# A change to a kernel

A Trainium2 kernel in raw Bass. Each change is traced through the code before it is run; then its result is given, and at the end why.

## The inputs

The reference program's inputs, by name, type and shape:

~~~text
L0_attn_x: float32 [2, 2048, 256]
L0_attn_W_attn: float32 [256, 768]
L0_attn_b_attn: float32 [768]
L0_attn_W_proj: float32 [256, 256]
L0_attn_b_proj: float32 [256]
L0_attn_omega: float32 [16, 128]
L0_ffn_Wg: float32 [4, 256]
L0_ffn_bg: float32 [4]
L0_ffn_Wi: float32 [1024, 256]
L0_ffn_Wo: float32 [256, 1024]
L0_ffn_A: float32 [4, 4, 256]
L0_ffn_B: float32 [4, 1024, 4]
L0_c: float32 [2, 256]
L0_wmod: float32 [256, 1536]
~~~

## The kernel

This version passes the check below. Parts that the changes do not touch are left out, as marked.

~~~python
from contextlib import ExitStack
import concourse.bass as bass
from concourse import mybir
P = 128
B, SEQ, C = 2, 2048, 256
H, DH, M = 16, 16, 128
F, E, R = 1024, 4, 4
T = 512
NT = T // P
KT = C // P
FT = F // P
NB = B * SEQ // T
BLOCKS_PER_ROW = SEQ // T
PAIRS = H // 2
GROUP = 4
GROUPS = H // GROUP
VA = P // GROUP
PAIR_ROWS = 2 * DH
XROWS = 3 * PAIR_ROWS + 4
LORA = E * R
LROWS = 96
LOGIT_ROW = 96
# ... lines 23 to 36 left out
        self.sem, self.per = sem, per
    def at(self, n, c):
        return n * self.per + c
def wait(eng, signal, n, c):
    eng.wait_ge(signal.sem, signal.at(n, c))
def build(nc, x, w_attn, b_attn, w_proj, b_proj, omega, wg, bg, wi, wo, lora_a, lora_b, cond, wmod,
          consts, norm_rows, out, parts_out, norms_out):
    ctx = ExitStack()
    with ctx:
        def sb(name, shape, dt=F32):
            return ctx.enter_context(nc.sbuf_tensor(name, shape, dt))
        def sig(name, per=0):
            return Signal(ctx.enter_context(nc.semaphore(name)), per)
# ... lines 50 to 55 left out
        wa_r, wa_l = sb("wa_r", [P, KT, 3 * C], F32R), sb("wa_l", [P, KT, 3 * C], F32R)
        wi_r, wi_l = sb("wi_r", [P, KT, F], F32R), sb("wi_l", [P, KT, F], F32R)
        wo_r, wo_l = sb("wo_r", [P, FT, C], F32R), sb("wo_l", [P, FT, C], F32R)
        wp_ga = sb("wp_ga", [P, B, KT, C])
        low_t = sb("low_t", [P, KT, P])
        lora_w = sb("lora_w", [LROWS, F], F32R)
# ... lines 62 to 65 left out
        v_bias = sb("v_bias", [P, C])
        bg_row = sb("bg_row", [P, E])
        neg_half, neg_one, eps = (sb(name, [P, NT]) for name in ("neg_half", "neg_one", "eps"))
        mod1 = sb("mod1", [P, B, 2 * KT])
        mod2 = sb("mod2", [P, B, 2 * C + 2 * KT])
        mod1_now = sb("mod1_now", [P, 2 * KT])
        mod2_now = sb("mod2_now", [P, 2 * C])
        mod2_cols = sb("mod2_cols", [P, 2 * KT])
        gb_now, bpg_now = (mod2_now[:, k * C:(k + 1) * C] for k in range(2))
        cT, sT = sb("cT", [P, KT, B]), sb("sT", [P, KT, B])
        tok = sb("tok", [P, NT, C])
        xr = sb("xr", [P, NT, C])
# ... lines 78 to 86 left out
        phkT = sb("phkT", [P, 2, 2, T])
        am_phk = sb("am_phk", [P, 3, GROUP, T])
        am = am_phk[:, 0]
# ... lines 90 to 94 left out
        tg = sb("tg", [P, 2, 2 * C])
        low1, low2 = norm_r[0:LROWS], norm_l[0:LROWS]
        mk1, mk2 = sb("mk1", [P, NT, LROWS]), sb("mk2", [P, NT, LROWS])
# ... lines 98 to 102 left out
        g, rho = phq[:, 1], am[:, 3]
        yT = phkT[:, 0]
        y = tg[:].rearrange("p b (t c) -> p (b t) c", t=2)
        g_r, g_l, low = qk_r[:, 0:3], qk_l[:, 0:3], qk_r[0:LROWS, 3]
        r2, lg = am[:, 0:2], am[:, 2]
        h_f = am_phk[:, 1, 0:2]
        flat = lambda ap: ap.rearrange("p a t -> p (a t)")
        wmod_raw = [[flat(phq[:, 0])[:, 2 * k * C:2 * (k + 1) * C] for k in range(KT)],
                    [flat(phq[:, 1])[:, 4 * k * C:4 * (k + 1) * C] for k in range(KT)]]
        wa_raw = [flat(phkT[:, k])[:, 0:3 * C] for k in range(KT)]
        wi_raw = [flat(am_phk[:, 2, 2 * k:2 * k + 2]) for k in range(2)]
# ... lines 114 to 120 stand in the diff
        s_rep = tg[:].rearrange("p b n -> p (b n)")[:, 0:KT * B * P].rearrange("p (k b m) -> p k b m", k=KT, b=B)
        def bank(name):
            return ctx.enter_context(nc.psum_tensor(name, [P, 512], F32))
        ring = [bank(f"ring{i}") for i in range(4)]
        pa = [bank("pa0"), bank("pa1")]
# ... lines 126 to 132 stand in the diff
        ld_mod = [sig("ld_mod0"), sig("ld_mod1")]
        ld_attn, ld_late, ld_low = sig("ld_attn"), sig("ld_late"), sig("ld_low")
        om_parts, om_moved = sig("om_parts"), sig("om_moved")
# ... lines 136 to 141 stand in the diff
        hT_ps, hT_r, hT_parts = sig("hT_ps", 2), sig("hT_r", 4), sig("hT_parts", 2)
        qk_ps, qk_full, sq_ready = sig("qk_ps", 4), sig("qk_full", 4), sig("sq_ready", 4)
        qk_split = sig("qk_split", 4)
        norm_mm, norm_full, norm_split = sig("norm_mm", 1), sig("norm_full", 1), sig("norm_split", 1)
        qk_out = [sig("q_out", 2 * 16), sig("k_out", 2 * 16)]
        norm_out, moved = sig("norm_out", 2 * 16), sig("moved", 10 * 16)
        v_ps, v_done = sig("v_ps", 2), sig("v_done", 2)
        proj_ps, exp_done = sig("proj_ps", PAIRS * TILES), sig("exp_done", PAIRS * TILES)
        a_ps, am_done = sig("a_ps", H), sig("am_done", H)
        prod_ps, d_ps = sig("prod_ps", GROUPS), sig("d_ps", GROUPS)
        copied = [sig("copied0", GROUPS), sig("copied1", GROUPS)]
        s_step, read_ps = sig("s_step", (NT + 1) * GROUPS), sig("read_ps", GROUPS)
        oT_added, o_ps, y_step = sig("oT_added", GROUPS), sig("o_ps", GROUPS), sig("y_step", 3 * GROUPS)
        mod2_set, mod1_set, mod2c_set = sig("mod2_set", 1), sig("mod1_set", 1), sig("mod2c_set", 1)
        yT_ps, yT_done, prj_ps = sig("yT_ps", 2), sig("yT_done", 2), sig("prj_ps", 2)
        xr_loaded, xr_biased, x2_step = sig("xr_loaded", 16), sig("xr_biased", 1), sig("x2_step", 2)
        ln2_vec, ln2_pool = sig("ln2_vec", 8), sig("ln2_pool", 4)
        h2n_ready = [sig("h2n_vec", 2), sig("h2n_act", 2)]
# ... lines 160 to 170 stand in the diff
        out_rows = out.rearrange("b (n t p) c -> (b n) p t c", p=P, t=NT)
        def block_rows(rows, n):
            return rows[n] if isinstance(n, int) else rows[bass.ds(n, 1)].rearrange("o p t c -> p (o t) c")
        def over_tiles(row, k):
            return row.rearrange("p (o w) -> p o w", o=1).broadcast_to([P, k, row.shape[1]])
# ... lines 176 to 179 left out
        def _(sp):
            def move(dst, src):
                return sp.dma_start(dst.bitcast(F32), src.bitcast(F32))
            def load(signal, *pairs):
                for dst, src in pairs:
                    sp.dma_start(dst, src, allow_slow_non_contiguous=True).then_inc(signal.sem, 16)
# ... lines 186 to 189 left out
            for half, w in enumerate((slice(0, 2 * C), slice(2 * C, 6 * C))):
                load(ld_mod[half], *((wmod_raw[half][k], wmod[k * P:(k + 1) * P, w]) for k in range(KT)))
            load(ld_attn, (om_f, omega), (nrow_f, norm_rows),
                 (wa_raw[0], w_attn[0:P, :]), (wa_raw[1], w_attn[P:C, :]),
                 (qk_bias[:], b_attn[0:2 * C].rearrange("(j p) -> p j", p=P)),
                 (v_bias[:], row_bc(b_attn[2 * C:3 * C], C)), (bp_row, row_bc(b_proj, C)),
                 (bg_row[:], row_bc(bg, E)))
            late = [(wi_raw[k].rearrange("p (t d) -> p t d", t=FT // 2),
                     wi.rearrange("(k t p) d -> k p t d", k=2, p=P)[k]) for k in range(2)]
            late += [(wo_raw[k], wo[k * P:(k + 1) * P, :]) for k in range(KT)]
            late += [(wp, w_proj.rearrange("(k p) n -> p k n", p=P))]
            late += [(lora_raw[:, :, e, :], lora_b[e].rearrange("(t p) r -> p t r", p=P)) for e in range(E)]
            assert len(late) == LATE_LOADS
            for dst, src in late:
                sp.dma_start(dst, src).then_inc(ld_late.sem, 16)
# ... lines 205 to 211 left out
            for a in range(2):
                for k, part in enumerate((om_r, om_l, om_r)):
                    row = k * PAIR_ROWS + a * DH
                    move(omega_x[row:row + DH, a * M:(a + 1) * M], part[:]).then_inc(om_moved.sem, 16)
# ... lines 216 to 218 left out
            def front_moves(n):
                def out(kind):
                    tiles = slice(2 * kind, 2 * kind + 2)
                    wait(sp, qk_split, n, 2 * kind + 2)
                    for part, src in enumerate((qk_r, qk_l)):
                        sp.dma_start(parts_out[part, tiles].rearrange("j p t -> p j t"),
                                     src[:, tiles, :].bitcast(F32)).then_inc(qk_out[kind].sem, 16)
                def back(kind):
                    wait(sp, qk_out[kind], n, 32)
                    for k, part in enumerate((0, 0, 1)):
                        src = parts_out[part, 2 * kind:2 * kind + 2].rearrange("j (i r) t -> r (j i) t", r=PAIR_ROWS)
                        sp.dma_start(xq[k * PAIR_ROWS:(k + 1) * PAIR_ROWS, kind].bitcast(F32),
                                     src).then_inc(moved.sem, 16)
# ... lines 232 to 234 left out
                wait(sp, norm_split, n, 1)
                for part, src in enumerate((norm_r, norm_l)):
                    sp.dma_start(norms_out[part], src[:].bitcast(F32)).then_inc(norm_out.sem, 16)
                back(1)
                wait(sp, norm_out, n, 32)
                for part in range(2):
                    row = 3 * PAIR_ROWS + 2 * part
                    for a in range(2):
                        src = norms_out[part].rearrange("(j r) t -> r j t", r=VA)[a * GROUP:(a + 1) * GROUP]
                        sp.dma_start(xq[row + a:row + a + 1].rearrange("o k (f i) t -> o (k f) i t", f=2).bitcast(F32),
                                     src.rearrange("i j t -> j i t").rearrange("(o j) i t -> o j i t", o=1))\
                            .then_inc(moved.sem, 16)
            def ffn_stores(n):
                dst = block_rows(out_rows, n)
                for b in range(2):
                    wait(sp, fin, n, b + 1)
# ... lines 251 to 262 left out
        def _(pe):
# ... lines 264 to 267 left out
            def setup_mods(step):
                pe.wait_ge(ld_mod[step].sem, 16 * KT)
                pe.wait_ge(set_silu.sem, 4)
                for m, which in enumerate((1, 0, 4, 3)):
                    if m // 2 != step:
                        continue
                    for half in range(KT):
                        col = (m * KT + half) * B
                        for k in range(KT):
                            mm = pe.matmul(pa[0][:, col:col + B],
                                      wmod_raw[step][k][:, (which - 2 * step) * C + half * P:][:, 0:P],
                                      sT[:, k, :], start=k == 0, stop=k == KT - 1)
                mm.then_inc(mods_ps.sem, 1)
            def setup_gates():
                for which, dst in ((2, pb[0]), (5, pb[1])):
                    for b in range(B):
                        for k in range(KT):
                            mm = pe.matmul(dst[:, b * C:(b + 1) * C], s_rep[:, k, b, :],
                                           wmod_raw[1][k][:, (which - 2) * C:(which - 1) * C],
                                           start=k == 0, stop=k == KT - 1)
                mm.then_inc(gates_ps.sem, 1)
            def transpose1(n):
                wait(pe, hn_ready, n, NT)
                for k in range(KT):
                    for t in range(NT):
                        mm = pe.transpose(ring[k][:, t * P:(t + 1) * P], tok[:, t, k * P:(k + 1) * P], ident)
# ... lines 294 to 303 left out
            def norms(n):
                wait(pe, sq_ready, n, 4)
                for j in range(4):
                    mm = pe.matmul(ring[0][j * VA:(j + 1) * VA, :], headsum, qk_sq[:, j, :], start=True, stop=True)
                mm.then_inc(norm_mm.sem, 1)
            def values(n):
                for t in range(NT):
                    dst = pb[t // 2][:, t % 2 * C:(t % 2 + 1) * C]
                    tt = slice(t * P, (t + 1) * P)
                    for k in range(KT):
                        mm = split3(dst, h_r[:, k, tt], h_l[:, k, tt],
                                    wa_r[:, k, 2 * C:3 * C], wa_l[:, k, 2 * C:3 * C], k == 0, k == KT - 1)
                    if t % 2:
                        mm.then_inc(v_ps.sem, 1)
            def setup_late():
                pe.wait_ge(ld_late.sem, 16 * LATE_LOADS)
                wait(pe, norm_split, 0, 1)
                for k in range(KT):
                    for half in range(2):
                        for t in range(4):
                            mm = pe.transpose(ring[2 * k + half][:, t * P:(t + 1) * P],
# ... lines 325 to 331 stand in the diff
                            f = (2 * q + t) * P
                            mm = pe.transpose((*pa, *pb)[q][:, (t * KT + k) * P:(t * KT + k + 1) * P],
                                              wo_raw[k][:, f:f + P], ident)
                    mm.then_inc(late_pe.sem, 1)
                pe.wait_ge(ld_low.sem, 16 * 4)
                pe.wait_ge(late_vec.sem, 1)
                for k in range(KT):
                    mm = pe.transpose(ring[0][:, k * P:(k + 1) * P], low_raw[:, k * P:(k + 1) * P], ident)
# ... lines 340 to 342 left out
                for half, src in enumerate((mk1, mk2)):
                    for t in range(4):
                        mm = pe.transpose(ring[1 + half][0:LROWS, t * P:(t + 1) * P], src[:, t, :], ident)
# ... lines 346 to 367 left out
            def scores(n, q, a):
# ... lines 369 to 376 left out
                for c in range(NT):
                    tt = slice(c * P, (c + 1) * P)
                    mm = pe.matmul(score_bank(q, a)[:, tt], phkT[:, q % 2, a, tt], phq[:, q // 2 % 2, 2 * (q % 2) + a, tt],
                                   start=True, stop=True)
                mm.then_inc(a_ps.sem, 1)
            def products(n, gr):
# ... lines 383 to 388 left out
                for j in range(GROUP):
                    rows = slice(j * VA, (j + 1) * VA)
                    for c in range(NT):
                        both = am_phk[:, 0:2 + gr % 2:1 + gr % 2, j, c * P:(c + 1) * P]
                        mm = pe.matmul(prod[rows, c], v_ones[:, c, GROUP * gr + j, :], both, start=True, stop=True)
# ... lines 394 to 400 left out
            def state_reads(n, gr):
                wait(pe, s_step, n, (NT + 1) * (gr + 1))
                for j in range(GROUP):
                    rows = slice(j * VA, (j + 1) * VA)
                    for c in range(NT):
                        mm = pe.matmul(prod[rows, c, 1, :], s_sb[:, c, rows], phq[:, gr % 2, j, c * P:(c + 1) * P],
# ... lines 407 to 452 left out
            def y_transpose(n):
                wait(pe, y_step, n, 3 * GROUPS)
                for k in range(KT):
                    for t in range(NT):
                        mm = pe.transpose(ring[k][:, t * P:(t + 1) * P], y[:, t, k * P:(k + 1) * P], ident)
                    mm.then_inc(yT_ps.sem, 1)
            def projection(n, front_next):
# ... lines 460 to 462 left out
                row = n // BLOCKS_PER_ROW
                for t in range(NT):
                    dst = pa[t // 2][:, t % 2 * C:(t % 2 + 1) * C]
                    for k in range(KT):
                        w = wp_ga[:, row, k, :] if isinstance(n, int) else \
                            wp_ga[:, bass.ds(row, 1), k, :].rearrange("p o c -> p (o c)")
                        mm = pe.matmul(dst, yT[:, k, t * P:(t + 1) * P], w, start=k == 0, stop=k == KT - 1)
# ... lines 470 to 481 stand in the diff
                    wait(pe, h2n_ready[t // 2], n, t % 2 + 1)
                    for k, dst in enumerate((ring[3], ring[1])):
                        mm = pe.transpose(dst[:, t * P:(t + 1) * P], tok[:, t, k * P:(k + 1) * P], ident)
                        if t == NT - 1:
                            mm.then_inc(h2_ps.sem, 1)
                for k in range(KT):
                    wait(pe, h2_full[k], n, 1)
                    mm = pe.matmul(ring[2][:], low_t[:, k, :], h_f[:, k, :], start=k == 0, stop=k == KT - 1)
# ... lines 490 to 497 stand in the diff
                rows = slice(LOGIT_ROW, LOGIT_ROW + E)
# ... lines 499 to 506 stand in the diff
                    for t in range(NT):
                        mm = pe.transpose(dst[0:LROWS, t * P:(t + 1) * P], src[:, t, :], ident)
                    mm.then_inc(mask_ps.sem, 1)
            def ratio(n):
                for t in range(NT):
                    mm = pe.transpose(pa[1][:, t * P:(t + 1) * P], r2[:, 0, t * P:(t + 1) * P], ident)
                mm.then_inc(rho_ps.sem, 1)
            def experts(n, front_next):
                tile = 0
                for f in range(FT + 3):
                    if f < FT:
                        if f == 0:
                            wait(pe, low_masked, n, 1)
                        w = slice(f * P, (f + 1) * P)
                        pe.matmul(z_bank[f % 4][:], lora_w[:, w], low1, start=False,
# ... lines 522 to 525 left out
                    if 4 <= f + 2 < FT:
                        base(n, f + 2)
                    if 1 <= f <= FT:
                        if f == 1:
                            wait(pe, low_masked, n, 2)
                        wait(pe, r1_done, n, f)
                        w = slice((f - 1) * P, f * P)
                        pe.matmul(z_bank[(f - 1) % 4][:], lora_w[:, w], low2, start=False, stop=True,
                                  skip_group_check=True).then_inc(z2_ps.sem, 1)
                    if front_next:
                        if f == 1:
                            wait(pe, v_done, n + 1, 2)
                        for _ in range(AHEAD.get(f, 0)):
                            features(n + 1, tile // TILES, [tile % TILES])
                            tile += 1
                    if f >= 3:
# ... lines 542 to 548 stand in the diff
                                        wo_r[:, k, :], wo_l[:, k, :], k == 0 and t % 2 == 0, k == FT - 1, True)
                        mm.then_inc(wo_mm.sem, 1)
            pe.wait_ge(ld_const.sem, 16)
            transpose1(0)
            setup_mods(0)
# ... lines 554 to 558 left out
            values(0)
            wait(pe, qk_split, 0, 4)
            setup_mods(1)
            wait(pe, v_done, 0, 2)
            setup_gates()
            setup_late()
# ... lines 565 to 570 stand in the diff
            pe.wait_ge(wp_done.sem, B)
            def after_attend(n, front_next):
                if front_next:
                    qk(n + 1, 2, [1])
                y_transpose(n)
# ... lines 576 to 590 left out
        def _(act):
            def setup():
# ... lines 593 to 595 left out
                act.activation(qk_bias[:], qk_bias[:], ACT.Copy, scale=Q_SCALE).then_inc(set_act.sem, 1)
            def front_hT(n):
                wait(act, mod1_set, n, 1)
                for k in range(KT):
                    wait(act, hT_ps, n, k + 1)
                    for dst in (h_f, h_r):
                        act.activation(dst[:, k, :], ring[k][:], ACT.Identity, bias=mod1_now[:, KT + k:KT + k + 1],
# ... lines 603 to 609 left out
            def front_norm(n):
                wait(act, norm_mm, n, 1)
                act.activation(norm_r[:], ring[0][:], ACT.Copy).then_inc(norm_full.sem, 1)
            def setup_late():
                for q in range(4):
                    act.wait_ge(late_pe.sem, q + 1)
                    w = slice(q % 2 * T, (q % 2 + 1) * T)
                    act.activation(wi_r[:, q // 2, w], ring[q][:], ACT.Copy).then_inc(late_act.sem, 1)
                for q in range(4):
                    act.wait_ge(late_pe.sem, 5 + q)
                    act.activation(wo_r[:, 2 * q:2 * q + 2, :].rearrange("p t c -> p (t c)"), (*pa, *pb)[q][:],
                                   ACT.Copy).then_inc(late_act.sem, 1)
                act.wait_ge(late_pe.sem, 9)
                act.activation(low_t[:].rearrange("p k m -> p (k m)"), ring[0][:, 0:KT * P],
                               ACT.Copy).then_inc(late_act.sem, 1)
                for half in range(2):
                    act.wait_ge(late_pe.sem, 10 + half)
                    act.activation(lora_w[:, half * T:(half + 1) * T], ring[1 + half][0:LROWS, :],
                                   ACT.Copy).then_inc(late_act.sem, 1)
            def features(n, q, tiles):
                for k in tiles:
# ... lines 631 to 633 left out
                    if k >= 4:
                        c = 2 * (k - 4) * P
                        dst = am_phk[:, 1 + slot, 2 * (q % 2):2 * (q % 2) + 2, c:c + 2 * P]\
                            .rearrange("p a (c m) -> p c a m", c=2)
                        src = proj_bank(tile)[:].rearrange("p (c a m) -> p c a m", c=2, a=2)
                    else:
                        dst = (phq[:, slot, 2 * (q % 2) + k // 2, :], phkT[:, q % 2, k // 2, :])[k % 2]
                        src = proj_bank(tile)[:]
                    act.activation(dst, src, ACT.Exp).then_inc(exp_done.sem, 1)
            def attend(n, front_next):
                features(n, 2, range(TILES))
                for gr in range(GROUPS):
# ... lines 646 to 649 left out
                    act.activation(prod_sb[:, 0:2].rearrange("p c k m -> p (c k m)"), pb[0],
                                   ACT.Copy).then_inc(copied[0].sem, 1)
# ... lines 652 to 657 left out
            def y_copy(n):
                for k in range(KT):
                    wait(act, yT_ps, n, k + 1)
                    act.activation(yT[:, k, :], ring[k][:], ACT.Copy).then_inc(yT_done.sem, 1)
            def ffn(n, front_next):
# ... lines 663 to 667 left out
                wait(act, h2_ps, n, 1)
                act.activation(h_f[:, 0, :], ring[3][:], ACT.Identity, bias=mod2_cols[:, KT:KT + 1],
                               scale=mod2_cols[:, 0:1]).then_inc(h2_full[0].sem, 1)
                for k in range(KT):
                    wait(act, h2_full[k], n, 1)
# ... lines 673 to 678 stand in the diff
                for f in range(FT + 3):
# ... lines 680 to 690 stand in the diff
            setup()
            act.wait_ge(set_act.sem, 2)
            front_hT(0)
            for j in range(4):
                front_qk(0, j)
# ... lines 696 to 715 left out
        def _(dve):
            def chain(signal):
                count = [0]
                def step(ins):
                    count[0] += 1
                    ins.then_inc(signal.sem, 1)
                    dve.wait_ge(signal.sem, count[0])
                return step
# ... lines 724 to 728 left out
            def setup_silu():
                step = chain(set_silu)
                c_col, s_col = (ap[:].rearrange("p k b -> p (k b)") for ap in (cT, sT))
                dve.wait_ge(set_act.sem, 1)
                step(dve.tensor_scalar(ex[:, 0, 0:KT * B], s_col, 1.0, None, ALU.add))
                step(dve.reciprocal(exo[:, 0, 0:KT * B], ex[:, 0, 0:KT * B]))
                step(dve.tensor_tensor(s_col, c_col, exo[:, 0, 0:KT * B], ALU.mult))
                step(dve.tensor_copy(s_rep.rearrange("p k b m -> p (k b) m"),
                                     last_bc(sT[:].rearrange("p k (b o) -> p (k b) o", o=1), P)))
            def setup_attention():
# ... lines 739 to 741 left out
                qk, v = slice(0, 2 * C), slice(2 * C, 3 * C)
                for k in range(KT):
                    dve.tensor_scalar(wa_r[:, k, qk], wa_raw[k][:, qk], Q_SCALE, None, ALU.mult).then_inc(set_wa.sem, 1)
                    dve.tensor_copy(wa_r[:, k, v], wa_raw[k][:, v]).then_inc(set_wa.sem, 1)
                dve.wait_ge(om_parts.sem, 2)
                dve.tensor_tensor(om_l[:], om_f, om_r[:].bitcast(F32), ALU.subtract).then_inc(om_parts.sem, 1)
                dve.wait_ge(set_wa.sem, 2 * KT)
                for k in range(KT):
                    dve.scalar_tensor_tensor(wa_l[:, k, qk], wa_raw[k][:, qk], Q_SCALE, wa_r[:, k, qk].bitcast(F32),
                                             ALU.mult, ALU.subtract).then_inc(set_wa.sem, 1)
                    dve.tensor_tensor(wa_l[:, k, v], wa_raw[k][:, v], wa_r[:, k, v].bitcast(F32),
                                      ALU.subtract).then_inc(set_wa.sem, 1)
            mod_step = chain(set_mod)
            def setup_mods(step):
                dve.wait_ge(mods_ps.sem, step + 1)
                mods = pa[0][:, 0:8 * B].rearrange("p (m b) -> p b m", b=B)[:, :, 4 * step:4 * step + 4]
                dst = (mod1, mod2)[step][:, :, (0, 2 * C)[step]:]
                mod_step(dve.tensor_scalar(dst[:, :, 0:KT], mods[:, :, 0:KT], 1.0, None, ALU.add))
                mod_step(dve.tensor_copy(dst[:, :, KT:2 * KT], mods[:, :, KT:2 * KT]))
# ... lines 761 to 778 stand in the diff
                    mod[:, bass.ds(row, 1), :].rearrange("p o c -> p (o c)")
            def normalize_apply(n, src, pool, ready):
                wait(dve, pool, n, 3)
                for t in range(NT if src is tok else 2):
                    dve.tensor_scalar(tok[:, t, :], src[:, t, :], mv[:, t, 0:1], rstd[:, t:t + 1],
                                      ALU.subtract, ALU.mult).then_inc(ready.sem, 1)
# ... lines 785 to 796 left out
            def h2_copy(n):
                wait(dve, h2_ps, n, 2)
                dve.tensor_scalar(h_f[:, 1, :], ring[1][:], mod2_cols[:, 1:2], mod2_cols[:, KT + 1:KT + 2],
                                  ALU.mult, ALU.add).then_inc(h2_full[1].sem, 1)
            def split_h(n, rounded, per, parts):
                for k in range(KT):
                    wait(dve, rounded, n, per * (k + 1))
                    dve.tensor_tensor(h_l[:, k, :], h_f[:, k, :], h_r[:, k, :].bitcast(F32),
                                      ALU.subtract).then_inc(parts.sem, 1)
            def split_qk(n, j):
                wait(dve, sq_ready, n, j + 1)
                dve.scalar_tensor_tensor(qk_l[:, j, :], qk_bank[j][:], qk_bias[:, j:j + 1],
                                         qk_r[:, j, :].bitcast(F32), ALU.add, ALU.subtract).then_inc(qk_split.sem, 1)
            def split_norm(n):
                wait(dve, norm_full, n, 1)
                dve.tensor_tensor(norm_l[:], ring[0][:], norm_r[:].bitcast(F32),
                                  ALU.subtract).then_inc(norm_split.sem, 1)
            def values(n):
                for b in range(2):
                    wait(dve, v_ps, n, b + 1)
                    dve.tensor_tensor(v_ones[:, 2 * b:2 * b + 2, :, 0:DH],
                                      pb[b].rearrange("p (t h d) -> p t h d", t=2, d=DH),
# ... lines 819 to 828 stand in the diff
                    dve.tensor_tensor(wi_l[:, q // 2, w], ring[q][:], wi_r[:, q // 2, w].bitcast(F32),
                                      ALU.subtract).then_inc(late_vec.sem, 1)
                for q in range(4):
                    dve.wait_ge(late_act.sem, 5 + q)
                    two = slice(2 * q, 2 * q + 2)
                    dve.tensor_tensor(wo_l[:, two, :].rearrange("p t c -> p (t c)"), (*pa, *pb)[q][:],
                                      wo_r[:, two, :].rearrange("p t c -> p (t c)").bitcast(F32),
                                      ALU.subtract).then_inc(late_vec.sem, 1)
                for half in range(2):
                    dve.wait_ge(late_act.sem, 10 + half)
# ... lines 839 to 844 stand in the diff
                                  score_bank(q, a)[:].rearrange("p (c t) -> p c t", c=NT),
                                  over_tiles(causal, NT), ALU.min).then_inc(am_done.sem, 1)
            def advance_state(n, gr):
                fresh = (n % BLOCKS_PER_ROW + BLOCKS_PER_ROW - 1) // BLOCKS_PER_ROW
                start = state[:, fresh, gr, :] if isinstance(n, int) else \
# ... lines 850 to 853 left out
                for c in range(NT):
                    wait(dve, s_step, n, c0 + c + 1)
                    after = s_sb[:, c + 1, :] if c + 1 < NT else state[:, 1, gr, :]
                    dve.tensor_tensor(after, s_sb[:, c, :], prod[:, c, 1, :], ALU.add).then_inc(s_step.sem, 1)
            def add_reads(n, gr):
                wait(dve, read_ps, n, gr + 1)
                dve.tensor_tensor(oT_sb[:], prod_sb[:, :, 0, :], prod[:, :, 1, :], ALU.add).then_inc(oT_added.sem, 1)
            def divide(n, gr):
# ... lines 862 to 865 left out
                dve.tensor_scalar(den[:], o[:, :, :, DH], EPS_DEN, None, ALU.add).then_inc(y_step.sem, 1)
# ... lines 867 to 869 left out
                dve.tensor_tensor(y[:, :, gr * GROUP * DH:(gr + 1) * GROUP * DH]
                                  .rearrange("p c (j d) -> p c j d", j=GROUP), o[:, :, :, 0:DH],
                                  rden[:].rearrange("p c (j o) -> p c j o", o=1).broadcast_to([P, NT, GROUP, DH]),
                                  ALU.mult).then_inc(y_step.sem, 1)
# ... lines 874 to 903 left out
            def residual(n):
                wait(dve, xr_biased, n, 1)
                for b in range(2):
                    wait(dve, prj_ps, n, b + 1)
                    two = xr[:, 2 * b:2 * b + 2, :].rearrange("p t c -> p (t c)")
                    dve.tensor_tensor(two, pa[b][:], two, ALU.add).then_inc(x2_step.sem, 1)
# ... lines 910 to 913 left out
                dve.tensor_copy(mod2_cols[:], row_of(mod2, n)[:, 2 * C:]).then_inc(mod2c_set.sem, 1)
                for t in range(NT):
                    dve.bn_aggr(mv[:, t, :], stats[:, t, :]).then_inc(ln2_vec.sem, 1)
            def router(n):
                count = [0]
                def link(ins):
                    count[0] += 1
                    ins.then_inc(rt.sem, 1)
                def after(c=None):
                    wait(dve, rt, n, c or count[0])
# ... lines 924 to 927 left out
                link(dve.tensor_tensor(logit, pa[0][:, 0:NT * E].rearrange("p (t e) -> p t e", e=E),
                                       over_tiles(bg_row[:], NT), ALU.add))
                after()
                def first_of_largest(values, largest, one):
                    link(dve.tensor_tensor(eq, values, col(largest), ALU.is_equal))
                    after()
                    link(dve.tensor_tensor(pr, eq, over_tiles(prio, NT), ALU.mult))
# ... lines 935 to 942 left out
                link(dve.scalar_tensor_tensor(rest, one1, PAD, logit, ALU.mult, ALU.add))
# ... lines 944 to 946 left out
                link(dve.tensor_tensor(ex[:, :, 0:E], logit, col(m1), ALU.subtract))
                link(dve.tensor_tensor(ex[:, :, E], m2, m1, ALU.subtract))
                assert count[0] == 10
                first_of_largest(rest, m2, one2)
                link(dve.tensor_tensor(diff, one2, one1, ALU.subtract))
# ... lines 952 to 956 left out
                                             .broadcast_to([P, NT, E, R])))
                wait(dve, rt_exp, n, 1)
                dve.tensor_copy(r2[:, 0, :].rearrange("p (t m) -> p t m", t=NT), last_bc(exo[:, :, E:E + 1], P))\
                   .then_inc(rt.sem, 1)
                dve.tensor_reduce(wsum[:], exo[:, :, 0:E], AX.X, ALU.add).then_inc(rt.sem, 1)
# ... lines 962 to 996 stand in the diff
                    dve.scalar_tensor_tensor(tg[:, t // 2, t % 2 * C:(t % 2 + 1) * C],
                                             pa[t // 2][:, t % 2 * C:(t % 2 + 1) * C], w1[:, t:t + 1], gb_now,
                                             ALU.mult, ALU.mult).then_inc(scaled.sem, 1)
                for b in range(2):
                    wait(dve, scaled, n + 1, 2 * b + 2)
                    dve.tensor_tensor(tg[:, b, :], tg[:, b, :],
# ... lines 1003 to 1008 stand in the diff
                dve.reciprocal(w1[:], wsum[:]).then_inc(rt.sem, 1)
                if front_next:
                    values(n + 1)
                experts(n)
                finish(n)
# ... lines 1014 to 1019 left out
            split_h(0, hT_r, 2, hT_parts)
            for j in range(4):
                split_qk(0, j)
            split_norm(0)
            values(0)
# ... lines 1025 to 1030 stand in the diff
                    split_qk(n + 1, 2)
                residual(n)
                if front_next:
                    split_qk(n + 1, 3)
                normalize_apply(n, xr, ln2_pool, h2n_ready[0])
                h2_copy(n)
                split_h(n, h2_r, 1, h2_parts)
# ... lines 1038 to 1046 left out
        def _(pool):
            def setup():
                pool.memset(low_raw, 0.0).then_inc(set_pool.sem, 1)
                pool.memset(mk1[:], 0.0).then_inc(set_pool.sem, 1)
                pool.memset(mk2[:], 0.0).then_inc(set_pool.sem, 1)
                pool.wait_ge(ld_late.sem, 16 * LATE_LOADS)
                pool.wait_ge(set_pool.sem, 3)
                for half, mk in enumerate((mk1, mk2)):
                    for q in range(3):
# ... lines 1056 to 1061 stand in the diff
                pool.tensor_tensor(var_eps[:], mv[:, :, 1], eps[:], ALU.add).then_inc(sem.sem, 1)
                wait(pool, sem, n, 2)
                pool.tensor_tensor(rstd[:], var_eps[:], neg_half[:], ALU.pow).then_inc(sem.sem, 1)
                wait(pool, sem, n, 3)
                pool.tensor_tensor(shift[:], neg_mean[:], rstd[:], ALU.mult).then_inc(sem.sem, 1)
            def attend(n, front_next):
                row = n // BLOCKS_PER_ROW
                src = mod2[:, row, 0:2 * C] if isinstance(n, int) else \
                    mod2[:, bass.ds(row, 1), 0:2 * C].rearrange("p o c -> p (o c)")
                pool.tensor_copy(mod2_now[:], src).then_inc(mod2_set.sem, 1)
                if front_next:
                    rstd_of(n + 1, ln1_vec, ln1_pool)
            def residual(n):
                wait(pool, xr_loaded, n, 16)
                wait(pool, mod2_set, n, 1)
                two = xr[:]
                pool.tensor_tensor(two, two, over_tiles(bpg_now, NT), ALU.add).then_inc(xr_biased.sem, 1)
            pool.wait_ge(set_const.sem, 3)
# ... lines 1080 to 1086 stand in the diff
                rstd_of(i, ln2_vec, ln2_pool)
                wait(pool, scaled, i + 1, NT)
            attend(NB - 1, False)
            residual(NB - 1)
            rstd_of(NB - 1, ln2_vec, ln2_pool)
# ... lines 1092 to 1094 left out
LATE_LOADS = 5 + E
def constants():
# ... lines 1097 to 1106 left out
    rows = np.zeros((4, 2 * M), np.float32)
    for part in range(2):
        for a in range(2):
            rows[2 * part + a, a * M:(a + 1) * M] = -0.5
    return {"consts": np.ascontiguousarray(consts), "norm_rows": rows}
# ... lines 1112 to 1114 left out
def kernel(**inputs):
# ... lines 1116 to 1121 left out
    for name in _INS:
        a = np.ascontiguousarray(inputs[name])
        arrays[f"in_{name}"] = a
        args.append(nc.dram_tensor(f"in_{name}", a.shape, mybir.dt.from_np(a.dtype), kind="ExternalInput").ap())
    out = nc.dram_tensor("out_x", (B, SEQ, C), F32, kind="ExternalOutput").ap()
    parts_out = nc.dram_tensor("qk_parts", (2, 4, P, T), F32, kind="Internal").ap()
    norms_out = nc.dram_tensor("norm_parts", (2, P, T), F32, kind="Internal").ap()
# ... lines 1129 to 1131 left out
~~~

## The check

Each version is built for the chip and then run in the instruction-level simulator with its race detector on. The run must end, and the outputs must be finite and agree with the reference within bounds. A version can fail by a data race, a semaphore race, a deadlock, NaN or inf, wrong values, a read of memory that it has not written, or a refusal by the build. The simulator fills memory that was never written with NaN and refuses most reads of bytes that still belong to an earlier tile.

## Change 1, to the kernel above

~~~diff
--- before.py
+++ after.py
@@ -114,7 +114,8 @@
         wo_raw = [flat(am[:, 2 * k:2 * k + 2]) for k in range(KT)]
         low_raw = tg[:, 1, 0:C]
         om_f, nrow_f = am_phk[0:DH, 1, 3, 0:M], am_phk[0:4, 1, 3, M:3 * M]
-        bp_row, gate_rows = flat(phkT[:, 0])[:, 3 * C:4 * C], am_phk[:, 1, 2].rearrange("p (b c) -> p b c", b=B)
+        bp_row = flat(phkT[:, 0])[:, 3 * C:4 * C]
+        gate_rows = [am_phk[:, 1, 2 + q].rearrange("p (b c) -> p b c", b=B) for q in range(2)]
         wp = flat(s_sb[:]).rearrange("p (k c) -> p k c", k=KT)
         ga_rows = prod_sb[:, 1:3].rearrange("p b k m -> p b (k m)")
         lora_raw = prod_sb[:, 0, 0, :].rearrange("p (t e r) -> p t e r", t=FT, e=E)
@@ -126,7 +127,7 @@
         prod = ctx.enter_context(nc.psum_tensor("prod", [P, NT, 2, P], F32))
         pb = [prod[:, 2 * b:2 * b + 2].rearrange("p c k m -> p (c k m)") for b in range(2)]
         qk_bank = [pa[0], pa[1], ring[2], ring[3]]
-        z_bank = [ring[0], ring[3], ring[1], ring[2]]
+        z_bank = [ring[3], ring[1], ring[0], ring[2]]
         score_bank = lambda q, a: (pa if q else pb)[a]
         proj_bank = lambda tile: pb[tile % 2] if tile < 2 * TILES else ring[tile % 4]
         ld_cond, ld_x, ld_const = sig("ld_cond"), sig("ld_x"), sig("ld_const")
@@ -136,6 +137,7 @@
         set_const, set_silu, set_wa, set_mod, set_gate = (sig("set_" + x) for x in ("const", "silu", "wa", "mod", "gate"))
         set_act, mods_ps, gates_ps, set_pool = sig("set_act"), sig("mods_ps"), sig("gates_ps"), sig("set_pool")
         wp_done = sig("wp_done")
+        gates_done = sig("gates_done")
         late_pe, late_vec, late_act = sig("late_pe"), sig("late_vec"), sig("late_act")
         x_loaded, tok_free = sig("x_loaded", 16), sig("tok_free", 1)
         ln1_vec, ln1_pool, hn_ready = sig("ln1_vec", 8), sig("ln1_pool", 4), sig("hn_ready", 4)
@@ -160,11 +162,12 @@
         h2_ps = sig("h2_ps", 2)
         h2_full, h2_r, h2_parts = [sig("h2_full0", 1), sig("h2_full1", 1)], sig("h2_r", 2), sig("h2_parts", 2)
         lg_ps, lg_done, lt_ps = sig("lg_ps", 1), sig("lg_done", 1), sig("lt_ps", 1)
-        low_split, low_masked = sig("low_split", 2), sig("low_masked", 2)
+        low_high, low_split, low_masked = sig("low_high", 1), sig("low_split", 1), sig("low_masked", 2)
         rt, rt_exp, mask_ps = sig("rt", 24), sig("rt_exp", 1), sig("mask_ps", 2)
         rho_ps, rho_done = sig("rho_ps", 1), sig("rho_done", 1)
         z1_ps, r1_done, z2_ps = sig("z1_ps", FT), sig("r1_done", FT), sig("z2_ps", FT)
-        g_step, wo_mm, fin = sig("g_step", 4 * FT), sig("wo_mm", FT), sig("fin", 2)
+        r2_done, g_sum, g_high, g_low = (sig(name, FT) for name in ("r2_done", "g_sum", "g_high", "g_low"))
+        wo_mm, fin = sig("wo_mm", FT), sig("fin", 2)
         scaled = sig("scaled", NT)
         out_done = sig("out_done", 32)
         x_rows = x.rearrange("b (n t p) c -> (b n) p t c", p=P, t=NT)
@@ -325,7 +328,7 @@
                                               wi_raw[half][:, t * C + k * P:t * C + (k + 1) * P], ident)
                         mm.then_inc(late_pe.sem, 1)
                 pe.wait_ge(set_mod.sem, 4)
-                pe.wait_ge(set_gate.sem, 6)
+                pe.wait_ge(set_gate.sem, 2)
                 for q in range(4):
                     for t in range(2):
                         for k in range(KT):
@@ -470,12 +473,12 @@
                     if t % 2:
                         mm.then_inc(prj_ps.sem, 1)
             def base(n, f, ks=range(KT)):
-                if f == 0:
-                    wait(pe, h2_parts, n, 2)
                 if f >= 4:
-                    wait(pe, g_step, n, 4 * (f - 4) + 1)
+                    wait(pe, r2_done, n, f - 3)
                 w = slice(f * P, (f + 1) * P)
                 for k in ks:
+                    if f == 0:
+                        wait(pe, h2_parts, n, k + 1)
                     split3(z_bank[f % 4][:], wi_r[:, k, w], wi_l[:, k, w], h_r[:, k, :], h_l[:, k, :], k == 0, False)
             def ffn_head(n, front_next):
                 for t in range(NT):
@@ -490,8 +493,6 @@
                     if k == 0:
                         mm.then_inc(tok_free.sem, 1)
                 mm.then_inc(lg_ps.sem, 1)
-                if front_next:
-                    wait(pe, norm_split, n + 1, 1)
                 base(n, 0, [0])
                 wait(pe, lg_done, n, 1)
                 base(n, 0, [1])
@@ -499,8 +500,12 @@
                 for t in range(NT):
                     mm = pe.transpose(pa[0][:, t * E:(t + 1) * E], lg[rows, t * P:(t + 1) * P], ident[rows, rows])
                 mm.then_inc(lt_ps.sem, 1)
-                for f in range(1, 4):
-                    base(n, f)
+                base(n, 1)
+                if front_next:
+                    wait(pe, norm_split, n + 1, 1)
+                base(n, 2)
+                wait(pe, low_high, n, 1)
+                base(n, 3)
             def masks(n):
                 for src, need, dst in ((mk1, 18, pa[1]), (mk2, 21, pa[0])):
                     wait(pe, rt, n, need)
@@ -542,7 +547,7 @@
                         k = f - 3
                         if k == 0:
                             wait(pe, rho_done, n, 1)
-                        wait(pe, g_step, n, 4 * k + 4)
+                        wait(pe, g_low, n, k + 1)
                         for t in range(NT):
                             tt = slice(t * P, (t + 1) * P)
                             mm = split3(pa[t // 2][:, t % 2 * C:(t % 2 + 1) * C], g_r[:, k % 3, tt], g_l[:, k % 3, tt],
@@ -565,6 +570,7 @@
             pe.wait_ge(om_moved.sem, 16 * 7)
             pe.nop().then_inc(tok_free.sem, 1)
             features(0, 0)
+            pe.wait_ge(gates_done.sem, 11)
             features(0, 1)
             pe.wait_ge(late_act.sem, 11)
             pe.wait_ge(late_vec.sem, 10)
@@ -673,6 +679,10 @@
                     act.activation(h_r[:, k, :], h_f[:, k, :], ACT.Copy).then_inc(h2_r.sem, 1)
                 wait(act, lg_ps, n, 1)
                 act.activation(lg, ring[2][:], ACT.Copy).then_inc(lg_done.sem, 1)
+                if front_next:
+                    for kind in range(2):
+                        wait(act, qk_out[kind], n + 1, 32)
+                act.activation(low, ring[2][0:LROWS, :], ACT.Copy).then_inc(low_high.sem, 1)
                 wait(act, rt, n, 10)
                 act.activation(exo[:], ex[:], ACT.Exp).then_inc(rt_exp.sem, 1)
                 tile = 0
@@ -680,11 +690,17 @@
                     if f < FT:
                         wait(act, z1_ps, n, f + 1)
                         if f >= 4:
-                            wait(act, g_step, n, 4 * (f - 3))
+                            wait(act, g_low, n, f - 3)
                         act.activation(g[:, f % 4, :], z_bank[f % 4][:], ACT.Relu).then_inc(r1_done.sem, 1)
                     if f == 0:
                         wait(act, rho_ps, n, 1)
                         act.activation(rho, pa[1][:], ACT.Copy).then_inc(rho_done.sem, 1)
+                    if 1 <= f <= FT:
+                        k = f - 1
+                        wait(act, g_sum, n, k + 1)
+                        if k >= 3:
+                            wait(act, wo_mm, n, k - 2)
+                        act.activation(g_r[:, k % 3, :], g[:, k % 4, :], ACT.Copy).then_inc(g_high.sem, 1)
                     for _ in range(AHEAD.get(f, 0) if front_next else 0):
                         features(n + 1, tile // TILES, [tile % TILES])
                         tile += 1
@@ -761,18 +777,9 @@
                 if step == 0:
                     dve.tensor_copy(mod1_now[:], mod1[:, 0, :]).then_inc(mod1_set.sem, 1)
             def setup_gates():
-                step = chain(set_gate)
                 dve.wait_ge(gates_ps.sem, 1)
                 for q, src in enumerate(pb):
-                    rows = src.rearrange("p (b c) -> p b c", b=B)
-                    gate = (ga_rows, mod2[:, :, 0:C])[q]
-                    tmp = gate_rows
-                    step(dve.tensor_copy(tmp, rows))
-                    step(dve.scalar_tensor_tensor(gate, tmp, -1.0, tmp, ALU.mult, ALU.max))
-                    step(dve.tensor_scalar(gate, gate, 0.25, None, ALU.max))
-                    step(dve.tensor_scalar(tmp, tmp, 0.0, 2.0, ALU.is_ge, ALU.mult))
-                    step(dve.scalar_tensor_tensor(gate, tmp, -1.0, gate, ALU.add, ALU.mult))
-                step(dve.tensor_tensor(mod2[:, :, C:2 * C], ga_rows, over_tiles(bp_row, B), ALU.mult))
+                    dve.tensor_copy(gate_rows[q], src.rearrange("p (b c) -> p b c", b=B)).then_inc(set_gate.sem, 1)
             def row_of(mod, n):
                 row = n // BLOCKS_PER_ROW
                 return mod[:, row, :] if isinstance(n, int) else \
@@ -819,10 +826,6 @@
                                       over_tiles(v_bias[:], 2).rearrange("p t (h d) -> p t h d", d=DH),
                                       ALU.add).then_inc(v_done.sem, 1)
             def setup_late():
-                dve.wait_ge(ld_late.sem, 16 * LATE_LOADS)
-                for row in range(B):
-                    dve.tensor_tensor(wp_ga[:, row], wp, over_tiles(ga_rows[:, row], KT),
-                                      ALU.mult).then_inc(wp_done.sem, 1)
                 for q in range(4):
                     dve.wait_ge(late_act.sem, q + 1)
                     w = slice(q % 2 * T, (q % 2 + 1) * T)
@@ -839,6 +842,12 @@
                     w = slice(half * T, (half + 1) * T)
                     dve.tensor_tensor(lora_w[32:64, w], ring[1 + half][32:64, :], lora_w[32:64, w].bitcast(F32),
                                       ALU.subtract).then_inc(late_vec.sem, 1)
+            def gate_projection():
+                dve.wait_ge(gates_done.sem, 5)
+                dve.wait_ge(ld_late.sem, 16 * LATE_LOADS)
+                for row in range(B):
+                    dve.tensor_tensor(wp_ga[:, row], wp, over_tiles(ga_rows[:, row], KT),
+                                      ALU.mult).then_inc(wp_done.sem, 1)
             def causal_scores(n, q, a):
                 wait(dve, a_ps, n, 2 * q + a + 1)
                 dve.tensor_tensor(am[:, 2 * (q % 2) + a, :].rearrange("p (c t) -> p c t", c=NT),
@@ -962,35 +971,28 @@
                 return count
             def mask_low(n, front_next):
                 if front_next:
-                    for kind in range(2):
-                        wait(dve, qk_out[kind], n + 1, 32)
-                wait(dve, lg_done, n, 1)
-                dve.tensor_copy(low, lg[0:LROWS]).then_inc(low_split.sem, 1)
+                    wait(dve, norm_out, n + 1, 32)
                 wait(dve, low_split, n, 1)
-                dve.tensor_tensor(low[64:96, :], lg[64:96], low[64:96, :].bitcast(F32),
-                                  ALU.subtract).then_inc(low_split.sem, 1)
-                if front_next:
-                    wait(dve, norm_out, n + 1, 32)
-                wait(dve, low_split, n, 2)
                 for q, (dst, src) in enumerate(((low1, pa[1][:]), (low2, pa[0][:]))):
                     wait(dve, mask_ps, n, q + 1)
                     dve.tensor_tensor(dst, low.bitcast(F32), src[0:LROWS],
                                       ALU.mult).then_inc(low_masked.sem, 1)
             def experts(n):
                 wait(dve, rho_done, n, 1)
-                for f in range(FT):
-                    wait(dve, z2_ps, n, f + 1)
-                    dve.scalar_tensor_tensor(r2[:, f % 2, :], z_bank[f % 4][:], 0.0, rho, ALU.max,
-                                             ALU.mult).then_inc(g_step.sem, 1)
-                    wait(dve, g_step, n, 4 * f + 1)
-                    dve.tensor_tensor(g[:, f % 4, :], g[:, f % 4, :], r2[:, f % 2, :], ALU.add).then_inc(g_step.sem, 1)
-                    wait(dve, g_step, n, 4 * f + 2)
-                    if f >= 3:
-                        wait(dve, wo_mm, n, f - 2)
-                    dve.tensor_copy(g_r[:, f % 3, :], g[:, f % 4, :]).then_inc(g_step.sem, 1)
-                    wait(dve, g_step, n, 4 * f + 3)
-                    dve.tensor_tensor(g_l[:, f % 3, :], g[:, f % 4, :], g_r[:, f % 3, :].bitcast(F32),
-                                      ALU.subtract).then_inc(g_step.sem, 1)
+                for f in range(FT + 1):
+                    if f < FT:
+                        wait(dve, z2_ps, n, f + 1)
+                        dve.scalar_tensor_tensor(r2[:, f % 2, :], z_bank[f % 4][:], 0.0, rho, ALU.max,
+                                                 ALU.mult).then_inc(r2_done.sem, 1)
+                    if f >= 1:
+                        k = f - 1
+                        wait(dve, g_high, n, k + 1)
+                        dve.tensor_tensor(g_l[:, k % 3, :], g[:, k % 4, :], g_r[:, k % 3, :].bitcast(F32),
+                                          ALU.subtract).then_inc(g_low.sem, 1)
+                    if f < FT:
+                        wait(dve, r2_done, n, f + 1)
+                        dve.tensor_tensor(g[:, f % 4, :], g[:, f % 4, :], r2[:, f % 2, :],
+                                          ALU.add).then_inc(g_sum.sem, 1)
             def finish(n):
                 wait(dve, wo_mm, n, FT)
                 for t in range(NT):
@@ -1003,6 +1005,10 @@
                                       xr[:, 2 * b:2 * b + 2, :].rearrange("p t c -> p (t c)"),
                                       ALU.add).then_inc(fin.sem, 1)
             def ffn_rest(n, front_next):
+                wait(dve, lg_done, n, 1)
+                wait(dve, low_high, n, 1)
+                dve.tensor_tensor(low[64:96, :], lg[64:96], low[64:96, :].bitcast(F32),
+                                  ALU.subtract).then_inc(low_split.sem, 1)
                 router(n)
                 mask_low(n, front_next)
                 wait(dve, rt, n, 23)
@@ -1025,6 +1031,7 @@
             setup_mods(1)
             setup_gates()
             setup_late()
+            gate_projection()
             def after_attend(n, front_next):
                 if front_next:
                     split_qk(n + 1, 1)
@@ -1056,6 +1063,22 @@
                         pool.tensor_copy(mk[:, :, 32 * q:32 * q + LORA],
                                          lora_raw[:, 4 * half:4 * half + 4].rearrange("p t e r -> p t (e r)"))\
                             .then_inc(set_pool.sem, 1)
+            def gates():
+                count = 0
+                for q, rows in enumerate(gate_rows):
+                    gate = (ga_rows, mod2[:, :, 0:C])[q]
+                    pool.wait_ge(set_gate.sem, q + 1)
+                    for ins in (lambda: pool.tensor_scalar(gate, rows, 0.0, 2.0, ALU.is_ge, ALU.mult),
+                                lambda: pool.tensor_scalar(gate, gate, -1.0, None, ALU.add),
+                                lambda: pool.tensor_tensor(rows, rows, gate, ALU.mult),
+                                lambda: pool.tensor_scalar(rows, rows, 0.25, None, ALU.max),
+                                lambda: pool.tensor_tensor(gate, rows, gate, ALU.mult)):
+                        ins().then_inc(gates_done.sem, 1)
+                        count += 1
+                        pool.wait_ge(gates_done.sem, count)
+                pool.tensor_tensor(mod2[:, :, C:2 * C], ga_rows, over_tiles(bp_row, B), ALU.mult)\
+                    .then_inc(gates_done.sem, 1)
+                pool.wait_ge(gates_done.sem, count + 1)
             def rstd_of(n, vec, sem):
                 wait(pool, vec, n, 2 * NT)
                 pool.tensor_tensor(neg_mean[:], mv[:, :, 0], neg_one[:], ALU.mult).then_inc(sem.sem, 1)
@@ -1080,7 +1103,7 @@
             rstd_of(0, ln1_vec, ln1_pool)
             setup()
             pool.wait_ge(set_mod.sem, 4)
-            pool.wait_ge(set_gate.sem, 11)
+            gates()
             with pool.Fori(0, NB - 1) as i:
                 attend(i, True)
                 residual(i)
~~~

### Trace

1. The hunks in order.
- `gate_rows` becomes two views, `am_phk[:, 1, 2]` and `am_phk[:, 1, 3]`; `bp_row` is unchanged.
- `z_bank` becomes ring3, ring1, ring0, ring2.
- New semaphores: `gates_done`, `low_high`, `r2_done`, `g_sum`, `g_high`, `g_low`. `g_step` goes, and `low_split` has 1 per block.
- PE `setup_late` waits `set_gate` 2 instead of 6.
- `base` waits `r2_done`, and `h2_parts` per k.
- `ffn_head` moves the `norm_split` wait and adds a `low_high` wait.
- PE `experts` waits `g_low`.
- PE waits `gates_done` 11 between `features(0, 0)` and `features(0, 1)`.
- ACT writes `low` and `g_r`.
- DVE `setup_gates` only copies PSUM out. `wp_ga` moves into `gate_projection`. `mask_low`, `experts` and `ffn_rest` follow the new split.
- Pool gains `gates()`, 11 instructions, in place of its wait on `set_gate` 11.

2. Gate banks. DVE copies `pb[0]` and `pb[1]`, giving `set_gate` 2. PE waits `set_gate` 2 before the `wo_raw` transposes into `(*pa, *pb)`. The last PSUM reader is DVE, and both copies are counted. GpSimd never touches PSUM: `gates()` uses `gate_rows`, `ga_rows`, `mod2` and `bp_row`, all in SBUF. This closes.

3. Pool arithmetic. For each q: sign = 2*(x>=0), then -1; x*sign = |x|; max with 0.25; times sign. This is the old formula. Each instruction waits for its own count, 1 to 10, so the Q7 cores are kept in step. The eleventh, `pool.tensor_tensor(mod2[:, :, C:2 * C], ga_rows, over_tiles(bp_row, B), ALU.mult)`, gives `gates_done` 11. `ga_rows` is final at count 5, which is what `gate_projection` waits for. The values are right.

4. `gate_rows[1]` is `am_phk[:, 1, 3]`, the home of `om_f` and `nrow_f`. DVE writes it after `gates_ps`, which PE raises after `v_done` and `qk_split` of block 0. DVE's read of `om_f` for `om_l` is earlier on the same queue; the code that completes the uses of `nrow_f` is left out, so nothing is claimed about it.

5. Who later writes `gate_rows`? ACT `features` with k >= 4 writes `am_phk[:, 1 + slot, 2 * (q % 2):2 * (q % 2) + 2, ...]`. For q=0 that is indices 0 and 1; for q=1 it is 2 and 3. PE waits `gates_done` 11 before `features(0, 1)`, and the ACT exponentials read those PE results. The two gate rows are covered.

6. Who later writes `bp_row`? It is `flat(phkT[:, 0])[:, 3 * C:4 * C]`, elements 768 to 1023 of the flattened 2 x 512, so it lies in `phkT[:, 0, 1, 256:512]`. ACT `features` writes `phkT[:, q % 2, k // 2, :]` for odd k. With q=0, k=3 the target is `phkT[:, 0, 1, :]`, flat 512 to 1023. That overwrites all of `bp_row` during `features(0, 0)`, which PE issues before its wait on `gates_done` 11.

7. Does anything else order Pool's eleventh instruction before that exponential? Before the change, DVE read `bp_row` at the end of `setup_gates`, and `step` waited for it. DVE then went on to `setup_late`, whose first `late_vec` increment came after; PE's `pe.wait_ge(late_vec.sem, 1)` in `setup_late` therefore covered `bp_row` before `features(0, 0)`. Now the read is on Pool, and DVE's `setup_late` runs right after the two copies, without any wait on `gates_done`. `late_vec` 1 says nothing about Pool.

8. Other paths. `gates_done` is new, and its only waits are Pool's own, DVE's 5 in `gate_projection` and PE's 11 after `features(0, 0)`. The wait for 5 precedes instruction eleven, and `gate_projection` stands after `setup_late` in any case. `set_pool` comes from Pool's `setup()`, which runs before `gates()`, and `ld_low` from SP's loads into `low_raw`, which wait for `set_pool` 1. `om_moved` concerns the omega and norm rows, whose moves do not read Pool's gates. Pool's next printed increment after `gates()` is `mod2_set` in `attend(0)`, used by the residual bias. Some ACT and PE waits of `features` are left out, but the diff adds no `gates_done` wait among them. So the write of `phkT[:, 0, 1]` and Pool's read of `bp_row` are unordered. Engines run independently and meet only at semaphores, as the Trainium skill says in its architecture page.

9. Could it also be late in practice? Pool has 11 serial instructions, preceded by its wait on `ld_late`; PE and ACT meanwhile do the late transposes and copies. Either may be first. If ACT were first, `mod2`'s projection bias would hold exp values, but the missing order already counts for the race detector.

10. `wp_ga` next. `wp` lies in `s_sb`, `ga_rows` in `prod_sb`. `wp_done` B is waited on by PE before attention, so ACT's copy into `prod_sb`, which follows PE products, cannot overtake `gate_projection`; DVE's own later writes of `s_sb` in attention likewise stand behind a wait on PE's work there. Pool's final read of `ga_rows` is covered by `gates_done` 11. This closes.

11. FFN head banks. f=0 uses ring3, whose reader ACT is behind `h2_parts` 1. f=1 uses ring1, read by DVE `h2_copy`, behind `h2_parts` 2. f=2 uses ring0 behind `norm_split` n+1. f=3 uses ring2, after `wait(pe, low_high, n, 1)`; ACT's `lg` copy and `low` copy both precede that increment. These close.

12. `low`. ACT writes it after both `qk_out` of n+1, so the stores from `qk_r` have landed. DVE subtracts rows 64 to 95 after `low_high`, raises `low_split`, and `mask_low` waits for it. DVE's `g_l` (in `qk_l`) inherits the `qk_out` order through `low_high`.

13. Expert loop. At f=0 DVE writes r2, raises `g_sum` 1. At ACT f=1: relu 1, `g_sum` 1, `g_high` 1. DVE f=1: r2, `g_high` 1, `g_low` 1, then `g_sum` 2. Middle, ACT f=4: waits `g_low` 1 for slot 0, then k=3 waits `wo_mm` 1, raised by PE at f=3 from `g_low` 1. Last, ACT f=8: k=7, `g_sum` 8 and `wo_mm` 5; DVE f=8 gives `g_low` 8, and PE f=10 takes it. r2 slot f%2 is rewritten at f only after `g_high` f-1, hence after `g_sum` f-1. No cycle appears.

14. Weighing. The steady-state rearrangement holds by the printed waits. The one fault is in setup: the `gates_done` wait protects `gate_rows`, while `bp_row`, read by the same Pool sequence, is overwritten by the q=0 exponential at k=3, with no ordering since the `late_vec` path no longer covers it. The forecast is a data race in SBUF on `phkT[:, 0, 1, 256:512]`, between Pool's read and ACT's write.

Verdict before the run: it fails with a data race (chance of passing: 8 in 100).

### Result

The version failed with a data race.

~~~text
RaceCondition: Single-core race (core 0)
READ(phkT) without proper synchronization with prior op WRITE(phkT) which is Activation instruction #30, but this READ is only synchronized with Activation instructions through #15.
Prior Instruction I-1953 : ACT Activation wait:S[proj_ps]>=4 out=[dt.float32@phkT_set+512:[[2048, 128], [1, 512]]] in=[dt.float32@prod_set+512:[[1024, 128], [1, 512]], 0, 1, 0] func=ActivationFunctionType.Exp  update:S[exp_done]++1
Current Instruction I-3378 :  PL TensorTensor wait:S[gates_done]>=10 out=[dt.float32@mod2_set+256:[[1032, 128], [516, 2], [1, 256]]] in=[dt.float32@prod_sb_set+256:[[1024, 128], [1, 512]], dt.float32@phkT_set+768:[[2048, 128], [0, 2], [1, 256]]] op=AluOpType.mult  update:S[gates_done]++1
~~~

## Trying a fix

Step 6 found this fault. I-1953 waits `proj_ps` 4 and writes `phkT` from 512, 512 elements; Pool's I-3378, waiting `gates_done` 10, reads `bp_row` there, from 768, 256 elements. It is ordered with Activation only through #15, not #30. PE's wait for 11 must precede `features(0, 0)`.

~~~diff
--- before.py
+++ after.py
@@ -570,6 +570,6 @@
             pe.wait_ge(om_moved.sem, 16 * 7)
             pe.nop().then_inc(tok_free.sem, 1)
+            pe.wait_ge(gates_done.sem, 11)
             features(0, 0)
-            pe.wait_ge(gates_done.sem, 11)
             features(0, 1)
             pe.wait_ge(late_act.sem, 11)
~~~

The fourth exponential waits for a PE result issued after `gates_done` 11, so Pool's read of `bp_row` comes first. No cycle is added: `gates()` needs `set_mod` 4, `set_gate` 2 and its own counts, all reachable before `features(0, 0)`. Both gate rows stay covered. The remaining risk is a second fault in the rewritten feed-forward part that the early stop hid; its printed waits appear to close, so passing is likely. Chance of passing: 87 in 100.

The patched version passed the check.

The pass confirms that holding PE at `gates_done` 11 before `features(0, 0)` orders the read, and that the check finds no second fault; the patched version was not run on a chip. This cures the fault. It gives up the overlap of the tiles before k = 3 with Pool's gate instructions. The wait need not precede all of `features(0, 0)`, as the text before the run has it: PE could instead wait between k = 2 and k = 3, since the earlier tiles do not write `bp_row`.

## Why change 1 failed

Rule, from the Trainium skill's architecture page and the code: engines are ordered only by semaphores. Before the change, DVE waited for its own read of `bp_row` before it went on to `setup_late`, so `late_vec` implied that the read was over. A wait that stands after the overwriting features are issued cannot replace that.

On a chip. A chip could likewise multiply exponentials into the projection bias; not run on a chip.

The trace in hindsight. The forecast before the run was right. Steps 6 to 8 decided it: the overlap, the lost `late_vec` path and the wait placed one feature group late. Step 8 could not see the left-out waits of `features`; the message shows that none of them orders the pair. Step 4 left `nrow_f` open; the patched version's pass under the race detector settles that for the simulator, as well as the rearranged expert loop.

To carry over. When a read of an aliased setup buffer moves to another engine, find the first later writer of each aliased range and check that a wait before it counts that read's own increment, or one that is itself ordered after the read.
